# A change to a kernel

A Trainium2 kernel in raw Bass. Each change is traced through the code before it is run; then its result is given, and at the end why.

## The inputs

From the reference program:

~~~python
kernel_name = 'mk_vit_tower_postln_d1_tok_img256_r4_55465c'
~~~

The reference program's inputs, by name, type and shape:

~~~text
x: float32 [4, 1, 1024, 64]
L0_tok_d_gamma_batched: float32 [1024, 1024]
L0_tok_Wq: float32 [64, 64]
L0_tok_bq: float32 [64]
L0_tok_Wk: float32 [64, 64]
L0_tok_bk: float32 [64]
L0_tok_Wv: float32 [64, 64]
L0_tok_bv: float32 [64]
L0_tok_Wo: float32 [64, 64]
L0_tok_bo: float32 [64]
L0_tok_prelu_a: float32 []
L0_attn_W_in: float32 [64, 256]
L0_attn_b_in: float32 [256]
L0_attn_W_conv: float32 [128, 128]
L0_attn_b_conv: float32 [128]
L0_attn_A_log: float32 [128, 16]
L0_attn_W_bc: float32 [128, 32]
L0_attn_b_bc: float32 [32]
L0_attn_W_dt: float32 [128, 128]
L0_attn_b_dt: float32 [128]
L0_attn_W_out: float32 [128, 64]
L0_attn_b_out: float32 [64]
L0_ffn_route_id: int32 [64]
L0_ffn_Wi: float32 [128, 64]
L0_ffn_bi: float32 [128]
L0_ffn_Wr: float32 [2, 16, 128, 128]
L0_ffn_br: float32 [2, 16, 128]
L0_ffn_Ws: float32 [2, 1, 128, 128]
L0_ffn_bs: float32 [2, 1, 128]
L0_ffn_Wo: float32 [64, 128]
L0_ffn_bo: float32 [64]
~~~

## The kernel

This version passes the check below. Parts that the changes do not touch are left out, as marked.

~~~python
from collections import namedtuple
from contextlib import ExitStack
import concourse.bass as bass
from concourse import mybir
F32 = mybir.dt.float32
BF16 = mybir.dt.bfloat16
I32 = mybir.dt.int32
ALU = mybir.AluOpType
ACT = mybir.ActivationFunctionType
AX = mybir.AxisListType
P = 128
IMAGES = 4
T = 1024
D = 64
INNER = 128
STATES = 16
HID = 128
EXPERTS = 16
LAYERS = 2
HALF = T // 2
TILES = T // P
GROUPS = 64
GROUPS_IMG = GROUPS // IMAGES
GROUP = T // GROUPS_IMG
STEPS = STATES
EPS = 1e-5
SPLIT = (0, IMAGES - 1)
Job = namedtuple("Job", "image state first halves at")
JOBS = []
for _b in range(IMAGES):
    for _first in (0, HALF) if _b in SPLIT else (0,):
        for _s in range(STATES):
            _halves = 1 if _b in SPLIT else 2
            JOBS.append(Job(_b, _s, _first, _halves, JOBS[-1].at + JOBS[-1].halves if JOBS else 0))
TOTAL = 2 * STATES * IMAGES
JOB_OF = {job.at + i: q for q, job in enumerate(JOBS) for i in range(job.halves)}
VECTOR_JOBS = [q for q, job in enumerate(JOBS)
               if job.state in ((0, 4, 5, 10, 14) if job.image == 0 and job.first else
                                (0, 4, 8, 10, 14) if job.image != IMAGES - 1 else (0, 2, 4, 5, 7, 9, 11, 13, 15))]
GPSIMD_JOBS = [q for q in range(len(JOBS)) if q not in VECTOR_JOBS]
LAST_JOB = len(JOBS) - 1
WORK_USES = 22
SIDE_BC, SIDE_Q, SIDE_K0, SIDE_V, SIDE_K1 = range(5)
SIDE_USES = 5
SIDE_AT = {11: SIDE_Q, 12: SIDE_K0, 13: SIDE_V, 14: SIDE_K1}
USE_YT, USE_OUT1, USE_VAR1, USE_F0, USE_L1, USE_L2, USE_OUT2, USE_VAR2, USE_ROWS = 0, 2, 3, 4, 6, 8, 10, 11, 12
TAIL_USES = 13
TAIL_SETUP = 0
WEIGH_STEPS = {1: (2, 3, 4, 5, 6, 6, 7, 7)}
QUARTER = HALF // 2
EARLY, LATE = 0, 1
RESIDUAL, REST, WHOLE = range(3)
TAIL_FILL = {
    (2, EARLY): ((USE_YT, WHOLE),), (2, LATE): ((USE_YT + 1, WHOLE),), (3, LATE): ((USE_OUT1, RESIDUAL),),
    (4, LATE): ((USE_OUT1, REST),), (5, LATE): ((USE_VAR1, WHOLE),), (6, LATE): ((USE_F0, WHOLE),),
    (7, LATE): ((USE_F0 + 1, WHOLE),), (8, LATE): ((USE_L1, WHOLE),), (9, LATE): ((USE_L1 + 1, WHOLE),),
    (11, LATE): ((USE_L2, WHOLE),), (12, LATE): ((USE_L2 + 1, WHOLE),), (13, LATE): ((USE_OUT2, RESIDUAL),),
    (14, LATE): ((USE_OUT2, REST),), (15, LATE): ((USE_VAR2, WHOLE),), (17, EARLY): ((USE_ROWS, WHOLE),),
}
ACT_TAIL = {4: USE_OUT1, 5: USE_VAR1, 6: USE_F0, 7: USE_F0 + 1, 14: USE_OUT2, 15: USE_VAR2, 17: USE_ROWS}
DVE_TAIL = {2: USE_YT, 3: USE_YT + 1, 6: USE_VAR1, 8: USE_L1, 11: USE_L1 + 1, 12: USE_L2, 13: USE_L2 + 1, 16: USE_VAR2}
TAIL_FROM = {
    USE_OUT1: (USE_YT, USE_YT + 1), USE_L1: (USE_F0,), USE_L1 + 1: (USE_F0 + 1,), USE_L2: (USE_L1,),
    USE_L2 + 1: (USE_L1 + 1,), USE_OUT2: (USE_L2, USE_L2 + 1),
}
ALONE = IMAGES - 1
LAST_STEPS = 19
RELUS = (USE_L1, USE_L1 + 1, USE_L2, USE_L2 + 1)
BESIDE = ALONE - 1
BESIDE_TAIL = (USE_YT, USE_OUT1, USE_F0, USE_L1, USE_L2, USE_OUT2, USE_VAR2, USE_ROWS)
BESIDE_WORK = (USE_YT + 1, USE_VAR1, USE_F0 + 1, USE_L1 + 1, USE_L2 + 1)
BESIDE_PE = {
    4: (USE_YT, USE_YT + 1), 7: (USE_OUT1,), 9: (USE_VAR1,), 12: (USE_F0, USE_F0 + 1), 14: (USE_L1,), 15: (USE_L1 + 1,),
    16: (USE_L2,), 17: (USE_L2 + 1,), 19: (USE_OUT2,), 21: (USE_VAR2,), 24: (USE_ROWS,),
}
BESIDE_Y = 2
BESIDE_ACT = {
    7: (USE_OUT1,), 9: (USE_VAR1,), 12: (USE_F0, USE_F0 + 1), 14: (USE_L1,), 15: (USE_L1 + 1,), 16: (USE_L2,),
    17: (USE_L2 + 1,), 19: (USE_OUT2,), 21: (USE_VAR2,), 24: (USE_ROWS,),
}
BESIDE_DVE = {5: (USE_YT,), 6: (USE_YT + 1,), 11: (USE_VAR1,), 23: (USE_VAR2,)}
BESIDE_STORE = 13
HALF_PE = {21: "y", 23: "out1", 25: "var1", 27: "f", 29: "layer1"}
HALF_ACT = {19: "y", 23: "square1", 25: "log1", 27: "f", 29: "layer1"}
HALF_DVE = {22: "y", 26: "var1"}
FULL_Y, FULL_OUT1, FULL_VAR1, FULL_F, FULL_L1, FULL_L2, FULL_OUT2, FULL_VAR2, FULL_ROWS = 1, 3, 4, 5, 7, 9, 11, 12, 13
F_YG, F_IN, F_L1, F_L2 = 1, 2, 3, 4
WARM_STEPS = (*range(2, 13), 19)
BIAS_ROWS = 96
BIAS_STEPS = 6
PACK = [
    ("w_q", D), ("w_k", P), ("wvb", P), ("wo_tok", D), ("w_main_t", 2 * D), ("w_conv", INNER), ("b_main", 1),
    ("b_conv", 1), ("bo_tok", 1), ("prelu_a", 1), ("eps", 1), ("a_log", STATES),
    ("biases", LAYERS * HID), ("expert", 1), ("always", 1),
    ("ident", P), ("w_gate", INNER), ("b_gate", 1), ("w_bc", 2 * STATES), ("b_bc", 1),
    ("w_dt", INNER), ("b_dt", 1), ("w_out_t", INNER), ("b_out", 1), ("w_i", HID), ("b_i", 1),
    ("w_o_t", HID), ("b_o", 1), ("centre", P), ("average", P), ("w_s", LAYERS * HID),
]
PACK_AT = {}
PACK_COLS = 0
for _name, _cols in PACK:
    PACK_AT[_name] = (PACK_COLS, _cols)
    PACK_COLS += _cols
PACK_FIRST, PACK_SECOND = PACK_AT["biases"][0], PACK_AT["ident"][0]
def vit_layer(nc, xT, gammaT, packed, routed_w, route, out):
    with ExitStack() as ctx:
        def sb(name, shape, dt=F32):
            return ctx.enter_context(nc.sbuf_tensor(name, shape, dt))
        def ps(name, shape):
            return ctx.enter_context(nc.psum_tensor(name, shape, F32))
        def sem(name):
            return ctx.enter_context(nc.semaphore(name))
        pack = sb("pack", [P, PACK_COLS])
        gam = sb("gam", [P, TILES, T])
        expert_w = sb("expert_w", [P, LAYERS, EXPERTS + 1, HID])
        group_w = sb("group_w", [P, GROUPS_IMG, LAYERS, HID])
        wvo = sb("wvo", [P, D])
        w_mc = sb("w_mc", [P, INNER])
        b_mc = sb("b_mc", [P, 1])
        neg_a = sb("neg_a", [P, STATES])
        neg_ba = sb("neg_ba", [P, 2])
        route_i = sb("route_i", [BIAS_ROWS, GROUPS], I32)
        route_f = sb("route_f", [BIAS_ROWS, GROUPS])
        route_eq = sb("route_eq", [BIAS_ROWS, GROUPS])
        onehot = sb("onehot", [BIAS_ROWS, GROUPS], BF16)
        bias_w = sb("bias_w", [BIAS_ROWS, LAYERS * HID], BF16)
        route_ok = sb("route_ok", [1, 2, GROUPS])
        route_x = sb("route_x", [1, GROUPS], I32)
        w_out_c = sb("w_out_c", [P, D])
# ... lines 130 to 165 left out
        work = ps("work", [P, T])
        acc_r = ps("acc_r", [P, HALF])
        tail = ps("tail", [P, HALF])
        bc_dram = nc.dram_tensor("bc_dram", (IMAGES, 2 * STATES, T), F32, kind="Internal").ap()
        def const(name, rows=P, row0=0):
            at, cols = PACK_AT[name]
            return pack[row0:row0 + rows, at:at + cols]
# ... lines 173 to 191 left out
        work_full = sem("work_full")
        work_read = sem("work_read")
# ... lines 194 to 227 left out
        side_read = sem("side_bank_read")
# ... lines 229 to 251 left out
        PHASES = range(-1, IMAGES + 2)
        def parts(p, n):
            k = STEPS * p + n
            if 0 <= p < IMAGES and p in SPLIT:
                return [(2 * k, 2 * k + 1), (2 * k + 1, 2 * k + 2)]
            return [(2 * k, 2 * k + 2)]
        def last_steps(p, n, i):
            steps = []
            if i == 0 and 0 <= p - 2 < ALONE - 1 and n + STEPS < LAST_STEPS:
                steps.append((p - 2, n + STEPS))
            if i == 0 and 0 <= p - 1 < BESIDE:
                steps.append((p - 1, n))
            return steps
        def step_of(p, n):
            head = p + 1 if 0 < p + 1 < IMAGES else None
            following = p + 2 if 0 < p + 1 and p + 2 < IMAGES else None
            return head, following, STEPS * p + n
        def scanned(k):
            return 0 <= k < STEPS * IMAGES
        def end_of(q):
            return JOBS[q].at + JOBS[q].halves
        def begun(low, high):
            return [q for q, job in enumerate(JOBS) if low <= job.at < high]
        def ended(low, high):
            return [q for q in range(len(JOBS)) if low < end_of(q) <= high]
        def own_limit(at):
            if at == 18:
                return 22
            if at + 2 < 0:
                return 0
            return end_of(JOB_OF[at + 2]) if at + 2 < TOTAL else TOTAL
        def on_vector(q):
            return q in VECTOR_JOBS
        def vector_made(q):
            return sum(JOBS[s].halves for s in VECTOR_JOBS if s < q)
        def gpsimd_made(q):
            return JOBS[q].at - vector_made(q)
        def job_with(made, jobs, piece):
            return [q for q in jobs if made(q) <= piece < made(q) + JOBS[q].halves][0]
        def halved(q):
            return JOBS[q].halves == 2 and JOBS[q].state >= TILES - 1
        def ub_made(q):
            return (ub_own, vector_made(q) + JOBS[q].halves) if on_vector(q) else (ub_ready, gpsimd_made(q) + JOBS[q].halves)
        def ring(at, halves):
            return slice(at % 6 * HALF, (at % 6 + halves) * HALF)
        def two_banks(at, halves):
            return slice(at % 2 * HALF, (at % 2 + halves) * HALF)
        def tokens(q):
            return slice(JOBS[q].first, JOBS[q].first + JOBS[q].halves * HALF)
        def work_use(b, use):
            return WORK_USES * (b - 1) + use
        def scores_at(b, j):
            return work, work_full, work_read, work_use(b, 2 * j)
        def conv_use(b):
            return work_use(b, 16)
        def gate_at(b):
            return work, work_full, work_read, work_use(b, 18)
        def dt_use(b):
            return work_use(b, 20)
        def side_use(b, use):
            return SIDE_USES * (b - 1) + use
        def weigh_step(b, j):
            return WEIGH_STEPS[b][j] if b in WEIGH_STEPS else j
        def u_made(image, first):
            return (2 if first else 1) if image == 0 else image + 2
        def carry_no(q):
            return STATES * SPLIT.index(JOBS[q].image) + JOBS[q].state + 1
        def quarters(rows):
            return rows.rearrange("p (g i t) -> p i g t", g=2, i=2)
        def first_pair(r):
            return (work if r % 2 else acc_y)[:, :].rearrange("p (i t) -> p i t", i=2)[:, :, 0:QUARTER]
        def first_mixed(r):
            return mixed[:, 0, r % 2 * HALF:(r % 2 + 1) * HALF]
        def first_half(g):
            return slice(g * HALF, (g + 1) * HALF)
        def first_columns(g):
            return slice(g * QUARTER, (g + 1) * QUARTER)
# ... lines 329 to 332 left out
        def first_bc_rows(g):
            return ln_q[:, g * P:(g + 1) * P]
# ... lines 335 to 341 left out
        def half_banks(g):
            if g == 0:
                return work[:, 0:HALF], work[:, HALF:T], acc_r[:, :]
            return slot[:, HALF:T], tail[:, :], slot[:, 0:HALF]
        def chunk(i):
            return slice(i * HALF // 2, (i + 1) * HALF // 2)
        def tail_filled(b, use):
            _, full, _, before = tail_at(b, use)
            return full, before + 1
        def tail_taken(b, use):
            _, _, read, before = tail_at(b, use)
            return read, before + 1
        block = ctx.enter_context(nc.Block())
        @block.sync
        def _(sp):
            sp.dma_start(x_in[0:D, :], xT[0]).then_inc(s_x, 16)
            def load_gamma(i, g, j0, j1):
                sp.dma_start(gam[:, j0:j1, first_half(g)],
                             gammaT[j0 * P:j1 * P, first_half(g)].rearrange("(j p) t -> p j t", p=P)).then_inc(s_gam[i], 16)
# ... lines 361 to 369 left out
            def rows(k, row0):
                b, n = k // STEPS, k % STEPS
                if b not in SPLIT:
                    return bc_dram[b, row0 + n, :].partition_broadcast(P)
                first, s = HALF * (n // TILES), 2 * (n % TILES)
                return bc_dram[b, row0 + s:row0 + s + 2, first:first + HALF].partition_broadcast(P)
            def into(rows_sb, k):
                here = rows_sb[:, k % 3 * T:(k % 3 + 1) * T]
                return here.rearrange("p (s t) -> p s t", s=2) if k // STEPS in SPLIT else here
            def load_c(k):
                if k >= 3:
                    sp.wait_ge(hc_ready, 2 * (k - 2))
                sp.dma_start(into(c_row, k), rows(k, STATES)).then_inc(c_loaded[k % 3], 16)
            def load_b(k):
                b, n = k // STEPS, k % STEPS
                if b == 0 and n in (0, STEPS // 2):
                    sp.wait_ge(bc_stored, 16 if n == 0 else 32)
                elif n == 0:
# ... lines 388 to 393 left out
            def look_up_group(b, g):
                chosen[g] = sp.value_load(route_x[0:1, GROUPS_IMG * b + g:GROUPS_IMG * b + g + 1],
                                          min_val=0, max_val=EXPERTS)
            def load_group(b, g):
                if b >= 1:
                    sp.wait_ge(*tail_filled(b - 1, USE_L2 + g // 8))
                sp.dma_start(group_w[:, g, :, :].unsqueeze(2), expert_w[:, :, bass.ds(chosen[g], 1), :])\
                    .then_inc(s_gw[g // 8], 16)
            def load_late_group(g):
                sp.wait_ge(work_read, work_use(ALONE, 2 * TILES))
                sp.dma_start(late_w[:, g, :, :].unsqueeze(2), expert_w[:, :, bass.ds(chosen[g], 1), :])\
                    .then_inc(s_lw[g // 8], 16)
# ... lines 406 to 417 left out
            def store_first_bc(g):
                sp.wait_ge(first_bc_read, g + 1)
                sp.dma_start(bc_dram[0, :, first_half(g)].rearrange("s (i c) -> i s c", i=4), first_bc_rows(g))\
                    .then_inc(bc_stored, 16)
            store_first_bc(0)
            for p in PHASES:
                for n in range(STEPS):
                    head, following, k = step_of(p, n)
                    if p == 0 and n == 4:
                        store_first_bc(1)
                    if head is not None and n == 11:
                        sp.wait_ge(side_read, side_use(head, SIDE_BC) + 1)
                        sp.dma_start(bc_dram[head, :, :].rearrange("s (i c) -> i s c", i=4), bc).then_inc(bc_stored, 16)
# ... lines 431 to 434 left out
                    if p == 0 and n == 1:
                        sp.wait_ge(next_full, 4)
                        sp.dma_start(x_in[0:D, :], xT[2]).then_inc(s_x, 16)
                    if p == 0 and n == STEPS - 1:
                        sp.wait_ge(side_full, side_use(head, SIDE_K1) + 1)
                        sp.dma_start(x_in[0:D, :], xT[3]).then_inc(s_x, 16)
# ... lines 441 to 465 left out
        def _(pe):
# ... lines 467 to 472 left out
            def folded_weights():
                nc.tensor.matmul(slot[:, HALF:HALF + INNER], const("w_main_t"), const("w_conv"), start=True, stop=True)
                nc.tensor.matmul(slot[:, HALF + INNER:HALF + INNER + 1], const("w_conv"), const("b_main"),
                                 start=True, stop=True).then_inc(setup_full, 1)
            def keep_warm(bank, times):
                for _ in range(times):
                    nc.tensor.matmul(bank[:, 0:2 * INNER], gam[:, 0, 0:P], gam[:, 0, 0:2 * INNER], start=True, stop=True)
            def keys(i, bank):
                return nc.tensor.matmul(bank, const("w_k"), x_in[:, i * HALF:(i + 1) * HALF], start=True, stop=True)
            def queries(bank):
                for i in range(2):
                    mm = nc.tensor.matmul(bank[D * i:D * i + D, :], const("w_q"), x_in[:, i * HALF:(i + 1) * HALF],
                                          start=True, stop=True)
                return mm
            def values(bank):
                for c in range(TILES):
                    mm = nc.tensor.matmul(bank[:, c * D:(c + 1) * D], x_in[:, c * P:(c + 1) * P], wvo[:, :],
                                          start=True, stop=True)
                return mm
# ... lines 492 to 504 left out
            def first_values():
                pe.wait_ge(s_wvo, 1)
                values(tail).then_inc(first_full, 1)
# ... lines 508 to 541 left out
            def first_from_xc(g):
                pe.wait_ge(first_xc, g + 1)
                if g == 0:
                    pe.wait_ge(s_pack2, 16)
                for i in range(4):
                    first = g * HALF + i * P
                    mm = nc.tensor.matmul(first_bc_bank[g][32 * i:32 * i + 32, :], const("w_bc"), y_t[:, first:first + P],
                                          start=True, stop=True, tile_position=(0, 32 * i))
                mm.then_inc(first_bc, 1)
                nc.tensor.matmul(first_dt_bank[g], const("w_dt"), y_t[:, first_half(g)], start=True, stop=True)\
                    .then_inc(first_dt, 1)
# ... lines 553 to 583 left out
            def next_values():
                pe.wait_ge(next_read, 1)
                values(acc_r).then_inc(next_full, 1)
            def side_projection(b, use):
                pe.wait_ge(side_read, side_use(b, use))
                if use == SIDE_Q:
                    pe.wait_ge(s_x, 16 * (b + 2))
                    mm = queries(acc_r)
                elif use == SIDE_V:
                    mm = values(acc_r)
                else:
                    mm = keys(use == SIDE_K1, acc_r[:, :])
                mm.then_inc(side_full, 1)
            def scores(b, j):
                pair, full, read, before = scores_at(b, j)
                if before:
                    pe.wait_ge(read, before)
                if b == 1 and j == 0:
                    pe.wait_ge(next_read, 3)
                if b >= 2 and j == 0:
                    pe.wait_ge(side_read, side_use(b, 0))
                for i in range(2):
                    nc.tensor.matmul(pair[:, i * HALF:(i + 1) * HALF], kT[D * i:D * i + D, j * P:(j + 1) * P],
                                     q2[D * i:D * i + D, :], start=True, stop=True).then_inc(full, 1)
# ... lines 608 to 661 left out
            def begin_tail(b, use):
                _, _, read, before = tail_at(b, use)
                if before:
                    pe.wait_ge(read, before)
# ... lines 666 to 670 left out
            def last_part(b, n, half_step):
                for use, part in TAIL_FILL.get((n, half_step), ()):
                    if part == RESIDUAL:
                        residual(b, use)
                    else:
                        fill_tail(b, use, part)
# ... lines 677 to 782 left out
                if part == "layer1":
                    half_layer(g, 0, 0, bank_a, chunk(0))
                    half_layer(g, 0, 1, bank_b, chunk(0))
                    nc.tensor.matmul(bank_c[:, chunk(0)], const("centre"), half_h1[g], start=True, stop=False,
                                     skip_group_check=True)
                if part in ("layer2", "layer2a"):
                    half_layer(g, 1, 0, bank_a, chunk(1))
                if part in ("layer2", "layer2b"):
                    half_layer(g, 1, 1, bank_b, chunk(1))
                if part == "out2":
                    for i in range(2):
                        pe.wait_ge(half_f_ready[g][i], F_L2)
                        mm = nc.tensor.matmul(bank_c[D * i:D * i + D, chunk(0)], w_o_c[:, :], half_f[g][:, chunk(i)],
                                              start=False, stop=True, skip_group_check=True)
                    mm.then_inc(full, 1)
                if part == "var2":
                    pe.wait_ge(half_sq[g], 2)
                    nc.tensor.matmul(bank_b[:, chunk(0)], const("average"), half_q[g], start=True, stop=True)\
                        .then_inc(full, 1)
                if part == "rows":
                    pe.wait_ge(half_out[g], 2)
                    for c in range(TILES // 4):
                        mm = nc.tensor.transpose(bank_a[:, c * P:(c + 1) * P], half_y[g][:, c * P:(c + 1) * P], ident)
                    mm.then_inc(full, 1)
            first_head()
            for p in range(IMAGES):
                for n in range(STEPS):
                    head, following, k = step_of(p, n)
                    for b, m in last_steps(p, n, 0):
                        last_part(b, m, EARLY)
                    if p == 0 and n == 0:
                        next_projections()
                    if p != ALONE:
                        for start, end in parts(p, n):
                            for q in ended(start - 4, end - 4):
                                states_out(q)
                    if head is not None and n < TILES:
                        tiles = [j for j in range(TILES) if weigh_step(head, j) == n]
                        for j in tiles[:-1]:
                            scores(head, j + 1)
                            retention(head, j)
                        for j in [j for j in range(TILES) if weigh_step(head, j) == n + 1][:1]:
                            scores(head, j)
                        for j in tiles[-1:]:
                            retention(head, j)
                    for i, (start, end) in enumerate(parts(p, n)):
                        if p == ALONE and 2 * n + i in WARM_STEPS:
                            keep_warm(work[:, HALF:T], 1)
                        if p == ALONE and 2 * n + i >= 22:
                            if 2 * n + i == 22:
                                pe.wait_ge(half_y_read[0], 2)
                            keep_warm(acc_y, 1)
                        if p == 0 and n >= 8 and n != 9:
                            if (n, i) == (8, 0):
                                pe.wait_ge(delta_ready, 2)
                            if (n, i) == (10, 0):
                                pe.wait_ge(first_gate_read, 2)
                            keep_warm(tail, 1)
                        if p == ALONE:
                            for q in ended(start - 4, end - 4):
                                states_out(q)
                            for use in BESIDE_PE.get(2 * n + i, ()):
                                fill_tail(BESIDE, use, WHOLE)
                            if 2 * n + i in HALF_PE:
                                if HALF_PE[2 * n + i] == "y":
                                    half_residual(0, half_banks(0)[2])
                                half_tail(0, HALF_PE[2 * n + i])
                    if head is not None and n == 9:
                        conv_product(head)
                        if head == 1:
                            first_gate_product()
                    if head is not None and n == 10:
                        from_xc(head)
                    if p == 0 and n == 1:
                        first_convolution(1)
                        next_values()
                    if p == 0 and n == 2:
                        first_from_xc(1)
                    if following is not None and n in SIDE_AT:
                        side_projection(head, SIDE_AT[n])
                    if following is not None and n == STEPS - 1:
                        scores(following, 0)
                    if p != ALONE:
                        for b, m in last_steps(p, n, 0):
                            last_part(b, m, LATE)
                    if head is not None and n == 9:
                        gate_product(head)
            def end_of_program():
                for q in ended(TOTAL - 4, TOTAL - 2):
                    states_out(q)
                half_residual(1, half_banks(1)[2])
                for q in ended(TOTAL - 2, TOTAL):
                    states_out(q)
                keep_warm(acc_y, 1)
                half_tail(1, "y")
                half_tail(1, "out1")
                half_tail(0, "layer2a")
                half_tail(1, "var1")
                half_tail(0, "layer2b")
                half_tail(1, "f")
                half_tail(0, "out2")
                half_tail(1, "layer1")
                half_tail(0, "var2")
                half_tail(1, "layer2")
                half_tail(0, "rows")
                half_tail(1, "out2")
                keep_warm(acc_y, 1)
                half_tail(1, "var2")
                keep_warm(acc_y, 3)
                half_tail(1, "rows")
            end_of_program()
        @block.scalar
        def _(act):
            act.dma_start(pack[:, 0:PACK_FIRST], packed[:, 0:PACK_FIRST]).then_inc(s_pack, 16)
            act.dma_start(pack[:, PACK_FIRST:PACK_SECOND], packed[:, PACK_FIRST:PACK_SECOND]).then_inc(s_pack3, 16)
            act.dma_start(route_i[:, :], route.partition_broadcast(BIAS_ROWS)).then_inc(s_route, 16)
            act.dma_start(pack[:, PACK_SECOND:], packed[:, PACK_SECOND:]).then_inc(s_pack2, 16)
            act.preload_act_table_set("natural_log_exp_and_others")
            act.wait_ge(s_pack, 16)
            nc.scalar.activation(neg_a[:, :], const("a_log"), ACT.Exp).then_inc(s_ea, 1)
            at = PACK_AT["bo_tok"][0]
            nc.scalar.activation(neg_ba[:, :], pack[:, at:at + 2], ACT.Copy, scale=-1.0).then_inc(s_neg, 1)
            def decay_exp(q, target, columns):
                job = JOBS[q]
                if job.state == 0 and job.image == 0:
                    act.wait_ge(delta_ready, 2 if job.first else 1)
                    act.wait_ge(s_na, 1)
                elif job.state == 0 and job.first == 0:
                    act.wait_ge(delta_ready, 2 * job.image + 2)
                op = nc.scalar.activation(target, delta[:, job.image % 2, columns], ACT.Exp,
                                          scale=neg_a[:, job.state:job.state + 1])
                op.then_inc(decay_ready, (columns.stop - columns.start) // HALF)
            def own_decay(q):
                made, halves = vector_made(q), JOBS[q].halves
                if made >= 2:
                    act.wait_ge(scan_done, end_of(job_with(vector_made, VECTOR_JOBS, made + halves - 3)))
                decay_exp(q, decay_own[:, two_banks(made, halves)], tokens(q))
            def fill_slot(q):
                job = JOBS[q]
                if on_vector(q) and job.state == 0 and (job.first == 0 or job.image == 0):
                    act.wait_ge(u_ready, u_made(job.image, job.first))
                in_halves = job.halves == 2 and q > 0 and halved(q - 1)
                for at, halves in ((job.at, 1), (job.at + 1, 1)) if in_halves else ((job.at, job.halves),):
                    if at + halves > 2:
                        act.wait_ge(scan_done, at + halves - 2)
                    first = job.first + (at - job.at) * HALF
                    columns = slice(first, first + halves * HALF)
                    if on_vector(q):
                        nc.scalar.activation(slot[:, two_banks(at, halves)], u[:, job.image % 2, columns], ACT.Copy)\
                            .then_inc(u_copied, halves)
                    else:
                        decay_exp(q, slot[:, two_banks(at, halves)], columns)
            def save_carry(q):
                job = JOBS[q]
                act.wait_ge(scan_done, end_of(q))
                at = ring(job.at, 1).stop - 1
                nc.scalar.activation(carry[:, job.state:job.state + 1], h[:, at:at + 1], ACT.Copy).then_inc(carry_saved, 1)
            def first_evictions():
                act.wait_ge(first_full, 1)
                nc.scalar.activation(q2[:, 0:QUARTER], acc_r[:, 0:QUARTER], ACT.Copy).then_inc(first_read, 1)
                act.wait_ge(first_full, 2)
                nc.scalar.activation(kT[:, 0:HALF], work[:, 0:HALF], ACT.Copy).then_inc(first_read, 1)
# ... lines 945 to 1003 left out
            def prelu_parts(b):
                act.wait_ge(gv_done, TILES * b)
                if b >= 2:
                    act.wait_ge(*tail_filled(b - 2, USE_OUT1))
                nc.scalar.activation(hT[:, b % 2, :], acc_r[:, :], ACT.Relu, bias=const("bo_tok")).then_inc(prelu_part, 1)
                nc.scalar.activation(acc_r[:, :], acc_r[:, :], ACT.Relu, bias=neg_ba[:, 0:1], scale=-1.0)\
                    .then_inc(prelu_part, 1)
# ... lines 1011 to 1020 left out
            def gates(b):
                pair, full, read, before = gate_at(b)
                if b >= 2:
                    act.wait_ge(*tail_taken(b - 2, USE_YT + 1))
                for i in range(2):
                    at = slice(i * HALF, (i + 1) * HALF)
                    act.wait_ge(full, before + i + 1)
                    nc.scalar.activation(gate[:, b % 2, at], pair[:, at], ACT.Silu, bias=const("b_gate")).then_inc(read, 1)
            def softplus_parts(b, columns=(0, 1)):
                if b >= 2:
                    act.wait_ge(decay_ready, 2 * STEPS * (b - 1))
                    act.wait_ge(u_ready, u_made(b - 2, HALF))
                for i in columns:
# ... lines 1034 to 1042 left out
            def y_out(b):
                act.wait_ge(hc_used, 2 * STEPS * (b + 1))
                nc.scalar.activation(y_t[:, :], acc_y[:, :], ACT.Copy).then_inc(y_read, 1)
            def last_part(b, n):
                if n == 1:
                    y_out(b)
                if n in ACT_TAIL:
                    take_tail(b, ACT_TAIL[n])
# ... lines 1051 to 1077 left out
                    nc.scalar.activation(f[:, i * HALF:(i + 1) * HALF], bank[:, :], ACT.Relu)\
                        .then_inc(tail_taken(b, use)[0], 1)
                if use in (USE_F0, USE_F0 + 1):
                    i = use - USE_F0
                    act.wait_ge(*tail_filled(b, use))
                    if b == 0:
                        out_at, bank = quarters(f[:, :])[:, i, :, :], bank[:, :].rearrange("p (g t) -> p g t", g=2)
                    else:
                        out_at, bank = f[:, i * HALF:(i + 1) * HALF], bank[:, :]
                    nc.scalar.activation(out_at, bank, ACT.Relu, bias=const("b_i")).then_inc(tail_taken(b, use)[0], 1)
            def half_tail(g, part):
                bank_a, bank_b, bank_c = half_banks(g)
                full = half_full[g]
                if part == "y":
                    act.wait_ge(hc_used, 2 * STEPS * ALONE + STATES * (g + 1))
                    if g == 0:
                        act.wait_ge(*tail_filled(ALONE - 1, USE_YT + 1))
                    for i in range(2):
                        columns = slice(g * HALF + i * HALF // 2, g * HALF + (i + 1) * HALF // 2)
                        nc.scalar.activation(y_t[:, columns], acc_y[:, columns], ACT.Copy).then_inc(half_y_read[g], 1)
                if part in ("square1", "square2"):
                    second = part == "square2"
                    act.wait_ge(full, FULL_OUT2 if second else FULL_OUT1)
                    nc.scalar.activation(half_q[g], bank_c[:, chunk(0)], ACT.Square, bias=b_c[:, second:second + 1])\
                        .then_inc(half_sq[g], 1)
                    if second:
                        act.wait_ge(half_out[g], 1)
                    nc.scalar.activation(half_x[g], bank_c[:, chunk(0)], ACT.Identity, bias=b_c[:, second:second + 1])\
                        .then_inc(half_x_ready[g], 1)
                if part in ("log1", "log2"):
                    second = part == "log2"
                    bank = bank_b if second else bank_a
                    act.wait_ge(full, FULL_VAR2 if second else FULL_VAR1)
                    nc.scalar.activation(bank[:, chunk(0)], bank[:, chunk(0)], ACT.Ln, bias=const("eps"))\
                        .then_inc(half_log[g], 1)
                    act.wait_ge(half_log[g], 3 if second else 1)
                    nc.scalar.activation(bank[:, chunk(0)], bank[:, chunk(0)], ACT.Exp, scale=-0.5)\
                        .then_inc(half_log[g], 1)
                if part == "f":
                    for i, bank in enumerate((bank_a, bank_b)):
                        if g == 0 or i == 0:
                            act.wait_ge(full, FULL_F + i)
                            nc.scalar.activation(half_f[g][:, chunk(i)], bank[:, chunk(0)], ACT.Relu, bias=const("b_i"))\
                                .then_inc(half_f_ready[g][i], 1)
                if part in ("layer1", "layer2", "layer2a", "layer2b"):
                    second = part != "layer1"
                    for i, bank in enumerate((bank_a, bank_b)):
                        if i == 1 if g or part == "layer2b" else part == "layer1" or i == 0:
                            act.wait_ge(full, (FULL_L2 if second else FULL_L1) + i)
                            nc.scalar.activation(half_f[g][:, chunk(i)], bank[:, chunk(second)], ACT.Relu)\
                                .then_inc(half_f_ready[g][i], 1)
                if part == "rows":
                    act.wait_ge(full, FULL_ROWS)
                    nc.scalar.activation(half_res[g], bank_a[:, chunk(0)], ACT.Copy).then_inc(half_rows[g], 1)
            first_head()
            for p in PHASES:
                for n in range(STEPS):
                    head, following, k = step_of(p, n)
                    if head is not None and head > 1 and n == 9:
                        convolution(head)
                    for i, (start, end) in enumerate(parts(p, n)):
                        for q in begun(start + 2, end + 2):
                            fill_slot(q)
                        if head == 1:
                            if (n, i) == (10, 1):
                                side_eviction(head, SIDE_BC)
                                softplus_parts(head, (0,))
                            if (n, i) == (11, 0):
                                softplus_parts(head, (1,))
                            if (n, i) == (11, 1):
                                softplus_curve(head)
                            if (n, i) == (7, 1):
                                prelu_parts(head)
                            if (n, i) == (9, 0):
                                convolution(head)
                            if (n, i) == (9, 1):
                                first_gates()
                                gates(head)
                                act.preload_act_table_set("natural_log_exp_and_others")
                        if i == 0 and head is not None:
                            if head > 1 and n == 7:
                                prelu_parts(head)
                            if head > 1 and n == 9:
                                gates(head)
                                act.preload_act_table_set("natural_log_exp_and_others")
                            if head > 1 and n == 10:
                                side_eviction(head, SIDE_BC)
                                softplus_parts(head)
                            if head > 1 and n == 11:
                                softplus_curve(head)
                        if p == 0 and (n, i) == (0, 1):
                            first_prelu_parts(1)
                            next_evictions((0, 1, 2))
                        if p == 0 and (n, i) == (1, 1):
                            act.preload_act_table_set("silu_and_others")
                            next_evictions((3,))
                            first_silu(1)
                            act.preload_act_table_set("natural_log_exp_and_others")
                        if p == 0 and (n, i) == (3, 0):
                            act.wait_ge(first_bc, 2)
                            nc.scalar.activation(first_bc_rows(1), first_bc_bank[1], ACT.Identity, bias=const("b_bc"))\
                                .then_inc(first_bc_read, 1)
                            first_softplus(1)
                        if i == 0 and following is not None and n in SIDE_AT:
                            side_eviction(head, SIDE_AT[n])
                        for q in ended(start, end):
                            if JOBS[q].halves == 1 and JOBS[q].first == 0:
                                save_carry(q)
                        for b, m in last_steps(p, n, i):
                            last_part(b, m)
                        for q in range(len(JOBS)):
                            if own_limit(start) <= JOBS[q].at < own_limit(end) and on_vector(q):
                                own_decay(q)
                        if p == ALONE:
                            if 2 * n + i == BESIDE_Y:
                                y_out(BESIDE)
                            if 2 * n + i in HALF_ACT:
                                half_tail(0, HALF_ACT[2 * n + i])
                            for use in BESIDE_ACT.get(2 * n + i, ()):
                                take_tail(BESIDE, use)
                    if head is not None and n == 8:
                        act.preload_act_table_set("silu_and_others")
            def end_of_program():
                half_tail(1, "y")
                half_tail(1, "square1")
                half_tail(0, "layer2a")
                half_tail(1, "log1")
                half_tail(0, "layer2b")
                half_tail(1, "f")
                half_tail(0, "square2")
                half_tail(1, "layer1")
                half_tail(0, "log2")
                half_tail(1, "layer2")
                half_tail(0, "rows")
                half_tail(1, "square2")
                half_tail(1, "log2")
                half_tail(1, "rows")
            end_of_program()
        @block.gpsimd
        def _(pool):
            def combine_weights():
                pool.wait_ge(s_pack2, 16)
                for layer in range(LAYERS):
                    at = PACK_AT["w_s"][0] + layer * HID
                    nc.gpsimd.tensor_tensor(expert_w[:, layer, EXPERTS, :], pack[:, at:at + HID], ident, ALU.add)\
                        .then_inc(s_ws, 1)
                pool.wait_ge(s_ws, 2)
                pool.wait_ge(s_rw, 16)
                for layer in range(LAYERS):
                    w = expert_w[:, layer, 0:EXPERTS, :]
                    nc.gpsimd.tensor_tensor(w, w, expert_w[:, layer, EXPERTS, :].unsqueeze(1)
                                            .broadcast_to([P, EXPERTS, HID]), ALU.add).then_inc(s_cw, 1)
                pool.wait_ge(s_cw, 2)
                pool.sem_inc(s_cw, 1)
            def drive(q):
                job, made = JOBS[q], gpsimd_made(q)
                k = job.at // 2
                if job.state == 1 and (job.first == 0 or job.image == 0):
                    pool.wait_ge(u_ready, u_made(job.image, job.first))
                pool.wait_ge(b_loaded[k % 3], 16 * (k // 3 + 1))
                if made + job.halves > 6:
# ... lines 1239 to 1249 left out
            def first_inputs():
                late = first_half(1)
                pool.wait_ge(delta_ready, 2)
                nc.gpsimd.tensor_tensor(u[:, 0, late], delta[:, 0, late], y_t[:, late], ALU.mult).then_inc(u_ready, 1)
            combine_weights()
            for p in PHASES:
                for n in range(STEPS):
                    if p == 0 and n == 5:
                        first_inputs()
                    for start, end in parts(p, n):
                        for q in ended(start - 2, end - 2):
                            if q != LAST_JOB:
                                weigh(q)
                        for q in begun(start + 2, end + 2):
                            if not on_vector(q):
                                drive(q)
        @block.vector
        def _(dve):
# ... lines 1268 to 1336 left out
            def scan_job(q):
                job = JOBS[q]
                for at, halves in ((job.at, 1), (job.at + 1, 1)) if halved(q) else ((job.at, job.halves),):
                    done = at + halves - job.at
                    here = two_banks(at, halves)
                    if on_vector(q):
                        drive(q, here, ring(at, halves), vector_made(q) + done)
                        factor, term = decay_own[:, two_banks(vector_made(q) + at - job.at, halves)], slot[:, here]
                    else:
                        dve.wait_ge(ub_ready, gpsimd_made(q) + job.halves)
                        factor, term = slot[:, here], ub[:, ring(gpsimd_made(q) + at - job.at, halves)]
                    dve.wait_ge(decay_ready, at + halves)
                    if at + halves > 6:
                        dve.wait_ge(hc_ready, at + halves - 6)
                        old = JOBS[JOB_OF[at + halves - 7]]
                        if old.halves == 1 and old.first == 0:
                            dve.wait_ge(carry_saved, carry_no(JOB_OF[at + halves - 7]))
                    initial = 0.0
                    if at > job.at:
                        dve.wait_ge(scan_done, at)
                        initial = h[:, ring(at - 1, 1).stop - 1:ring(at - 1, 1).stop]
                    elif job.first:
                        dve.wait_ge(carry_saved, carry_no(q))
                        initial = carry[:, job.state:job.state + 1]
                    nc.vector.tensor_tensor_scan(h[:, ring(at, halves)], factor, term, initial, ALU.mult, ALU.add)\
                        .then_inc(scan_done, halves)
            def weigh_last():
# ... lines 1364 to 1367 left out
                nc.vector.tensor_tensor(hc[:, here], h[:, here], c_row[:, here], ALU.mult).then_inc(hc_own, 1)
            def weight_scores(b, j):
                pair, full, read, before = scores_at(b, j)
                if b == 1 and j == 0:
                    dve.wait_ge(first_kept, 2 * TILES)
                if b > 1 and j == 0:
                    dve.wait_ge(bc_stored, 16 * (b + 1))
                if b > 1 and j == 1:
                    dve.wait_ge(u_ready, u_made(b - 1, HALF))
                if TILES * (b - 1) + j >= 2:
                    dve.wait_ge(gv_done, TILES * (b - 1) + j - 1)
                for i in range(2):
                    at = slice(i * HALF, (i + 1) * HALF)
                    dve.wait_ge(full, before + i + 1)
                    nc.vector.tensor_tensor(mixed[:, j % 2, at], gam[:, j, at], pair[:, at], ALU.mult).then_inc(read, 1)
            def prelu(b):
                dve.wait_ge(prelu_part, 2 * b)
                nc.vector.scalar_tensor_tensor(out=hT[:, b % 2, :], in0=acc_r[:, :], scalar=neg_ba[:, 1:2],
                                               in1=hT[:, b % 2, :], op0=ALU.mult, op1=ALU.add).then_inc(h_ready, 1)
# ... lines 1387 to 1426 left out
                        scan_job(0)
                centred_weights()
            def step_sizes(b):
                dve.wait_ge(sp_step, 6 * b)
                for i in range(2):
                    at = slice(i * HALF, (i + 1) * HALF)
                    nc.vector.tensor_tensor(delta[:, b % 2, at], work[:, at], delta[:, b % 2, at], ALU.add)\
                        .then_inc(delta_ready, 1)
                dve.wait_ge(delta_ready, 2 * b + 2)
                dve.sem_inc(work_read, 2)
            def inputs(b):
                dve.wait_ge(delta_ready, 2 * b + 2)
                nc.vector.tensor_tensor(u[:, b % 2, :], delta[:, b % 2, :], xc, ALU.mult).then_inc(u_ready, 1)
            def last_part(b, n):
                if n in DVE_TAIL:
                    take_tail(b, DVE_TAIL[n])
            def take_tail(b, use):
                bank = tail_at(b, use)[0]
                if use in (USE_YT, USE_YT + 1):
                    at = slice((use - USE_YT) * HALF, (use - USE_YT + 1) * HALF)
                    dve.wait_ge(*tail_filled(b, use))
                    if b == 0:
                        dve.wait_ge(first_gate_read, 2)
                    else:
                        _, _, read, before = gate_at(b)
                        dve.wait_ge(read, before + 2)
                    nc.vector.tensor_tensor(yg[:, at], gate[:, b % 2, at], bank[:, :], ALU.mult)\
                        .then_inc(tail_taken(b, use)[0], 1)
                if use in RELUS:
                    i = (use - USE_L1) % 2
                    dve.wait_ge(*tail_filled(b, use))
                    nc.vector.tensor_scalar(f[:, i * HALF:(i + 1) * HALF], bank[:, :], 0.0, None, ALU.max)\
                        .then_inc(tail_taken(b, use)[0], 1)
                if use in (USE_VAR1, USE_VAR2):
                    count = 2 * b + (use == USE_VAR2)
                    dve.wait_ge(ln_log, 2 * count + 2)
                    if use == USE_VAR1 and b:
                        dve.wait_ge(*tail_filled(b - 1, USE_OUT2))
                    if use == USE_VAR2 and b:
                        dve.wait_ge(*tail_filled(b - 1, USE_ROWS))
                    nc.vector.tensor_tensor(h1T[:, :] if use == USE_VAR1 else ln_y[:, :], ln_x[:, :], bank[:, :],
                                            ALU.mult).then_inc(ln_out, 1)
                    dve.wait_ge(ln_out, count + 1)
                    dve.sem_inc(tail_taken(b, use)[0], 1)
            def half_tail(g, part):
                bank_a, bank_b, bank_c = half_banks(g)
                full = half_full[g]
                if part == "y":
                    for i, bank in enumerate((bank_a, bank_b)):
                        dve.wait_ge(full, FULL_Y + i)
                        at = g * HALF + i * HALF // 2
                        nc.vector.tensor_tensor(half_f[g][:, chunk(i)], gate[:, ALONE % 2, at:at + HALF // 2],
                                                bank[:, chunk(0)], ALU.mult).then_inc(half_f_ready[g][i], 1)
                if part in ("var1", "var2"):
                    second = part == "var2"
                    bank = bank_b if second else bank_a
                    dve.wait_ge(half_log[g], 4 if second else 2)
                    dve.wait_ge(half_x_ready[g], 1 + second)
                    nc.vector.tensor_tensor((half_y if second else half_h1)[g], half_x[g], bank[:, chunk(0)], ALU.mult)\
                        .then_inc(half_out[g], 1)
                if part == "f":
                    dve.wait_ge(full, FULL_F + 1)
                    nc.vector.tensor_scalar(half_f[g][:, chunk(1)], bank_b[:, chunk(0)], const("b_i"), 0.0, ALU.add, ALU.max)\
                        .then_inc(half_f_ready[g][1], 1)
                if part in ("layer1", "layer2"):
                    second = part == "layer2"
                    dve.wait_ge(full, FULL_L2 if second else FULL_L1)
                    nc.vector.tensor_scalar(half_f[g][:, chunk(0)], bank_a[:, chunk(second)], 0.0, None, ALU.max)\
                        .then_inc(half_f_ready[g][0], 1)
            first_head()
            for p in PHASES:
                for n in range(STEPS):
                    head, following, k = step_of(p, n)
                    tiles = [j for j in range(TILES) if head is not None and weigh_step(head, j) == n]
                    for i, (start, end) in enumerate(parts(p, n)):
                        for j in tiles[i:i + 1]:
                            weight_scores(head, j)
                        for q in ended(start, end):
                            if q:
                                scan_job(q)
                        if p == ALONE:
                            for b, m in last_steps(p, n, i):
                                last_part(b, m)
                            for use in BESIDE_DVE.get(2 * n + i, ()):
                                take_tail(BESIDE, use)
                            if 2 * n + i in HALF_DVE:
                                half_tail(0, HALF_DVE[2 * n + i])
                    if head is not None and n == 8:
                        prelu(head)
                    if p == 0 and n == 1:
                        first_prelu(1)
                    if p == 0 and n == 4:
                        first_step_sizes(1)
                    if head is not None and n == 12:
                        step_sizes(head)
                    if head is not None and n == 13:
                        inputs(head)
                    if p != ALONE:
                        for b, m in last_steps(p, n, 0):
                            last_part(b, m)
            def end_of_program():
                weigh_last()
                half_tail(1, "y")
                half_tail(1, "var1")
                half_tail(1, "f")
                half_tail(1, "layer1")
                half_tail(0, "var2")
                half_tail(1, "layer2")
                half_tail(1, "var2")
            end_of_program()
def kernel(**inputs):
    import numpy as np
    import concourse.bacc as bacc
    from concourse.bass_utils import run_bass_kernel_spmd
    a = {name: np.ascontiguousarray(value) for name, value in inputs.items()}
    tok = {n[len("L0_tok_"):]: v for n, v in a.items() if n.startswith("L0_tok_")}
    att = {n[len("L0_attn_"):]: v for n, v in a.items() if n.startswith("L0_attn_")}
    ffn = {n[len("L0_ffn_"):]: v for n, v in a.items() if n.startswith("L0_ffn_")}
    packed = np.zeros((P, PACK_COLS), np.float32)
    def place(name, value, row0=0, col0=0):
        at = PACK_AT[name][0] + col0
        packed[row0:row0 + value.shape[0], at:at + value.shape[1]] = value
    place("wvb", tok["Wv"].T)
    place("wvb", tok["bv"][:, None], 0, D)
    place("w_q", tok["Wq"])
    place("w_q", tok["bq"][None, :], D)
    for i in range(2):
        place("w_k", tok["Wk"], 0, D * i)
        place("w_k", tok["bk"][None, :], D, D * i)
    for i in range(2):
        place("w_main_t", att["W_in"][:, 0:INNER].T, 0, D * i)
        place("w_gate", att["W_in"][:, INNER:], D * i)
        place("bo_tok", tok["bo"][:, None], D * i)
    place("b_main", att["b_in"][0:INNER, None])
    place("b_gate", att["b_in"][INNER:, None])
    place("wo_tok", tok["Wo"])
    place("prelu_a", np.broadcast_to(tok["prelu_a"].reshape(1, 1), (P, 1)))
    place("ident", np.eye(P, dtype=np.float32))
    place("w_conv", att["W_conv"])
    place("b_conv", att["b_conv"][:, None])
    place("w_bc", att["W_bc"])
    for i in range(4):
        place("b_bc", att["b_bc"][:, None], 2 * STATES * i)
    place("w_dt", att["W_dt"])
    place("b_dt", att["b_dt"][:, None])
    place("a_log", att["A_log"])
    place("w_out_t", att["W_out"].T)
    place("w_o_t", ffn["Wo"])
    for i in range(2):
        place("b_out", att["b_out"][:, None], D * i)
        place("b_o", ffn["bo"][:, None], D * i)
        place("centre", np.eye(D, dtype=np.float32) - np.float32(1.0 / D), D * i, D * i)
        place("average", np.full((D, D), 1.0 / D, np.float32), D * i, D * i)
        place("w_i", ffn["Wi"].T, D * i)
    place("b_i", ffn["bi"][:, None])
    place("eps", np.full((P, 1), EPS, np.float32))
    for layer in range(LAYERS):
        for i in range(3):
            place("biases", ffn["br"][layer], 32 * i, HID * layer)
            place("biases", ffn["bs"][layer, 0][None, :], 32 * i + EXPERTS, HID * layer)
        place("w_s", ffn["Ws"][layer, 0].T, 0, HID * layer)
# ... lines 1588 to 1599 left out
    args = [nc.dram_tensor(name, v.shape, mybir.dt.from_np(v.dtype), kind="ExternalInput").ap()
            for name, v in arrays.items()]
    out = nc.dram_tensor("out", (IMAGES, T, D), F32, kind="ExternalOutput").ap()
# ... lines 1603 to 1606 left out
~~~

## The check

Each version is built for the chip and then run in the instruction-level simulator with its race detector on. The run must end, and the outputs must be finite and agree with the reference within bounds. A version can fail by a data race, a semaphore race, a deadlock, NaN or inf, wrong values, a read of memory that it has not written, or a refusal by the build. The simulator fills memory that was never written with NaN and refuses most reads of bytes that still belong to an earlier tile.

## Change 1, to the kernel above

~~~diff
--- before.py
+++ after.py
@@ -46,7 +46,7 @@
 USE_YT, USE_OUT1, USE_VAR1, USE_F0, USE_L1, USE_L2, USE_OUT2, USE_VAR2, USE_ROWS = 0, 2, 3, 4, 6, 8, 10, 11, 12
 TAIL_USES = 13
 TAIL_SETUP = 0
-WEIGH_STEPS = {1: (2, 3, 4, 5, 6, 6, 7, 7)}
+WEIGH_STEPS = {1: (2, 3, 4, 5, 6, 6, 7, 7), 2: (1, 2, 3, 4, 5, 6, 7, 7), 3: (1, 2, 3, 4, 5, 6, 7, 7)}
 QUARTER = HALF // 2
 EARLY, LATE = 0, 1
 RESIDUAL, REST, WHOLE = range(3)
@@ -860,8 +860,6 @@
                         first_from_xc(1)
                     if following is not None and n in SIDE_AT:
                         side_projection(head, SIDE_AT[n])
-                    if following is not None and n == STEPS - 1:
-                        scores(following, 0)
                     if p != ALONE:
                         for b, m in last_steps(p, n, 0):
                             last_part(b, m, LATE)
@@ -1155,7 +1153,7 @@
                                 gates(head)
                                 act.preload_act_table_set("natural_log_exp_and_others")
                         if i == 0 and head is not None:
-                            if head > 1 and n == 7:
+                            if head > 1 and n == 8:
                                 prelu_parts(head)
                             if head > 1 and n == 9:
                                 gates(head)
@@ -1504,6 +1502,9 @@
                         for q in ended(start, end):
                             if q:
                                 scan_job(q)
+                        if len(parts(p, n)) == 1:
+                            for j in tiles[1:]:
+                                weight_scores(head, j)
                         if p == ALONE:
                             for b, m in last_steps(p, n, i):
                                 last_part(b, m)
~~~

### Trace

1. Hunks.
- H1: `WEIGH_STEPS` gains (1,2,3,4,5,6,7,7) for images 2 and 3. Touches PE `scores`/`retention`, DVE `weight_scores`, `work`, `mixed`, `acc_r`, `work_full`, `work_read`, `gv_done`.
- H2: removes `scores(following, 0)` at n=15 with its waits on `work_read`, `next_read`, `side_read`.
- H3: ACT `prelu_parts(head)` for head>1 moves from n=7 to n=8. Touches `hT`, `acc_r`, `prelu_part`.
- H4: DVE runs `tiles[1:]` after `scan_job` when a step has one part.

2. Is every `scores(b, 0)` still issued? `following` is 2 at p=0 and 3 at p=1, so H2 removed `scores(2,0)` and `scores(3,0)`. The line `weigh_step(head, j) == n + 1][:1]` now gives tile 0 at n=0 of p=1 (head 2) and p=2 (head 3). By hand for head 2: n=0 `scores(0)`; n=1 `scores(1)`, `retention(0)`; n=5 `scores(5)`, `retention(4)`; n=6 `scores(6)`, `retention(5)`; n=7 tiles=[6,7]: `scores(7)`, `retention(6)`, `retention(7)`. Each tile gets one of each. The waits of H2 sit inside `scores` and travel with it.

3. DVE counts. p=1 and p=2 are not in `SPLIT`=(0,3), so `parts` has one entry. `tiles[0:1]` takes tiles 0..6 at n=1..7, and H4 adds tile 7 at n=7. At p=0 there are two parts and H4 is idle. At p=-1, 4 and 5 `tiles` is empty. Increments of `work_read`, `work_full` and `gv_done` keep their number.

4. Does `work` change hands safely? `scores(2,0)` waits `work_read` ≥ `work_use(2,0)` = 22, completed by `sem_inc(work_read, 2)` in `step_sizes(1)` at p=0, n=12. `scores(3,0)` waits 44. A middle tile, `scores(2,4)`, waits 30, the two reads of tile 3. `keep_warm(work...)` runs only at p=3, and `BESIDE` tails too. `last_steps` at p=1, 2 serves images 0 and 1; `tail_at` is left out. The counting wait orders each fill after the previous read.

5. `side_read` wait: `side_use(2,0)` = 5, met by the K1 eviction of head 1 at p=0, n=14. It orders the `kT`, `q2` reads as before, one step later.

6. Deadlock at n=7, p=1. PE order: `states_out`, `scores(2,7)` (waits `work_read` ≥ 36, DVE tile 6), `retention(6)`, `retention(7)`, `last_part(0, 7, LATE)`. DVE order: tile 6 (waits `gv_done` ≥ 13, retention 5 at PE n=6), `scan_job`, tile 7 (waits `gv_done` ≥ 14, `work_full` 37 and 38), then `last_part`. Does the scan need PE work behind `retention(7)`? It waits `decay_ready`, `ub_ready`, `hc_ready` ≥ at+halves−6, and these come from ACT `fill_slot` two steps' worth ahead and from GpSimd. ACT issued that `fill_slot` at n=6. Ahead of it at ACT n=5 stands `take_tail(USE_VAR1)`, filled at PE n=5 LATE, behind `retention(4)` and DVE tile 4 at n=5. All point backwards.

7. ACT n=7: `fill_slot`, then `take_tail(USE_F0+1)`, filled at PE n=7 LATE behind `retention(7)` and so behind DVE tile 7 and scan 7. `own_decay` follows it only for jobs with `own_limit(start) <= at < own_limit(end)` and `on_vector(q)`. `own_limit(start)` = end of the job at start+2, i.e. start+4, so the job is the one scanned at n=9. Scan 7 does not need it, and no cycle forms. At PE n=6, `retention(5)` needs DVE n=6 only, and DVE n=6 ends with `take_tail(USE_VAR1)` on `ln_log` from ACT n=5.

8. H3 order. ACT n=8: `fill_slot`, then `prelu_parts` waits `gv_done` ≥ 16 (24 for b=3), from PE n=7, and `tail_filled(b-2, USE_OUT1)`, filled at n=4. DVE `prelu` at n=8 follows scan 8, whose decay came at ACT n=7 or n=6. `prelu_part` ≥ 2b still guards its `acc_r` and `hT` reads. The next `acc_r` writers are `from_xc` at n=10 and `side_projection`; the guard of `from_xc` lies in lines left out, and both guards rest on semaphores whose counts are unchanged. At n=8 `prelu_parts` still precedes the `silu_and_others` preload, and the Trainium skill, "ScalarE: Activation LUTs", puts relu in every set.

9. `mixed` hazards. Tile j writes `mixed[:, j % 2]` after `gv_done` ≥ 8(b−1)+j−1, the retention of tile j−2; tile 7 of image 2 waits 14, retention 5. Tile 0 waits `bc_stored`, tile 1 waits `u_ready`, both keyed on j and not on n. `y_out` writes `y_t` at n=1 under `hc_used`, unmoved. The aliasing of `mixed` is in lines left out; moving tiles later crosses no printed writer within n ≤ 7, and `convolution` at n=9 follows `prelu_parts` on ACT.

10. `retention`'s first write to `acc_r` moves from n=0 to n=1, later than the K1 eviction that `scores(b,0)` waits for. `retention` is left out.

11. Weighing. No space, operand or count changes, and no printed wait points forward. The riskiest new access is the H4 write of `mixed[:, 1]` by tile 7, closed by `dve.wait_ge(gv_done, TILES * (b - 1) + j - 1)` and `dve.wait_ge(full, before + i + 1)`. A deadlock or race through unseen lines remains possible. A pass is forecast.

Verdict before the run: it passes the check (chance of passing: 85 in 100).

### Result

The version passed the check. It also gave the right result on a Trainium2 chip.

## Why change 1 passed

A near version failed with a data race:

~~~text
PsumBankConflict: PSUM bank conflict (core 0): DVE READ(work) and the earlier PE WRITE(work) both use PSUM bank 4, partitions 0-31, and nothing orders them: the earlier instruction is PE instruction #309 and engine DVE is only synchronized with PE instructions through #299.
Prior Instruction I-1880 :  PE Matmult wait:S[side_bank_read]>=5 out=[dt.float32@work_set:[[1024, 128], [1, 512]]] in=[dt.float32@q2_set:[[512, 64], [1, 512]], dt.float32@kT_set:[[1024, 64], [1, 128]]] start_tensor_calc=True stop_tensor_calc=True tile_size=(64, 128) tile_position=(0, 0)  update:S[work_full]++1
[cut]
~~~

From that version to this one:

~~~diff
--- before.py
+++ after.py
@@ -861,6 +861,4 @@
                     if following is not None and n in SIDE_AT:
                         side_projection(head, SIDE_AT[n])
-                    if following is not None and n == STEPS - 1:
-                        scores(following, 0)
                     if p != ALONE:
                         for b, m in last_steps(p, n, 0):
~~~

The change could most easily have broken in the count on `work_full`. `weight_scores` trusts `dve.wait_ge(full, before + i + 1)`, which names the right matmul only if each `scores(b, j)` is issued exactly once. This rule comes from the code.

With tile 0 at step 1 in `WEIGH_STEPS`, the line `weigh_step(head, j) == n + 1][:1]` already issues `scores(head, 0)` at n=0. Deleting `scores(following, 0)` leaves a single issue.

The near version kept both issues. The message shows a PE matmul of `kT` and `q2` into `work` with `side_bank_read>=5`, which is `side_use(2, 0)`, so it is `scores(2, 0)`.
- The n=15 issue takes `work_full` from 22 to 24 and meets DVE's waits for 23 and 24.
- The n=0 issue waits only for `work_read` ≥ 22 and `side_read` ≥ 5, both already met at n=15, and rewrites the same banks.
- PE #309 is the printed matmul. DVE's wait for `work_full` ≥ 23 orders its read after the first issue, so the write that nothing orders is the second issue. The message does not print #299.

The Trainium skill, "PSUM — Partial Sum Buffer", states that two engines on one bank and quadrant at once raise an error and can return wrong data. The near version on a chip: not run. In the original kernel tile 0 of images 2 and 3 had step 0, so the n=15 line was its only issue.

The trace in hindsight. The forecast was right. Step 2 decided it: "Each tile gets one of each". Step 11 ranked the `mixed` write as the riskiest access rather than this count.

Step 1 lists `next_read` among the waits of the removed call. That wait stands under `b == 1`, and `following` is only 2 or 3, so the removed call never carried it.

Step 6 has two false phrases:
- "`gv_done` ≥ 13, retention 5 at PE n=6". At one increment per retention, 13 = 8 + 5, reached by `retention(4)` at PE n=5. Retention 5 gives 14, as step 9 has it.
- "two steps' worth ahead". `begun(start + 2, end + 2)` is two halves ahead, which is one step.

Steps 4, 8, 9 and 10 rested on left-out lines (`tail_at`, `from_xc`, `side_eviction`, the `mixed` aliasing, `retention`). The run ended with no deadlock or race reported there.

To carry over. When a schedule table moves a tile so that a generic look-ahead line now issues its producer, count the issues of that producer per tile, special-case lines included, against the consumer's wait value. With two issues the first meets the reader's wait, and the second rewrites the PSUM bank with nothing to order it against the read.
